# A change to a kernel

A Trainium2 kernel in Tile for eight cores. Each change is traced through the code before it is run; then its result is given, and at the end why.

## The inputs

From the reference program:

~~~python
kernel_name = 'mk_adj_resnorm_d2_adj_256_42c066'
~~~

The reference program's inputs, by name, type and shape, before any split over the cores:

~~~text
x: bfloat16 [16, 1024, 256]
adj: bfloat16 [16, 1024, 1024]
L0_gnn_W: bfloat16 [256, 256]
L0_gnn_a1: bfloat16 [256]
L0_gnn_a2: bfloat16 [256]
L0_gnn_g1: bfloat16 [1024]
L0_gnn_b1: bfloat16 [1024]
L0_gnn_g2: bfloat16 [1024]
L0_gnn_b2: bfloat16 [1024]
L0_gnn_g3: bfloat16 [256]
L0_gnn_b3: bfloat16 [256]
L1_gnn_W: bfloat16 [4, 256, 256]
L1_gnn_w1: bfloat16 [4, 256]
L1_gnn_b1: bfloat16 [4]
L1_gnn_w2: bfloat16 [4, 256]
L1_gnn_b2: bfloat16 [4]
L1_gnn_alpha: bfloat16 [4]
L1_gnn_bias: bfloat16 [4, 256]
~~~

## The kernel

This version passes the check below. Parts that the changes do not touch are left out, as marked.

~~~python
import concourse.bass as bass
import concourse.tile as tile
from concourse import mybir
from concourse.kernels.custom_comms.operand import get_peer_info
from concourse.libnrt import PhysicalAddress, logical_to_physical_core_id
from concourse.masks import make_identity
AF = mybir.ActivationFunctionType
OP = mybir.AluOpType
BF = mybir.dt.bfloat16
F32 = mybir.dt.float32
AX = mybir.AxisListType
N = 1024
NB = 2
NT = 8
F = 256
H = 4
EPS = 1e-5
BIG = 1e13
F1MAX = 36.0
def input_shard_spec():
    return {}
def exact_path(tc, ins, out, sv):
    nc = tc.nc
    V, G, S, T = nc.vector, nc.gpsimd, nc.scalar, nc.tensor
    MUL, ADD, SUB, MAX, MIN = OP.mult, OP.add, OP.subtract, OP.max, OP.min
    x, adj = ins["x"], ins["adj"]
    hd = nc.dram_tensor("hd", [16, N, F], F32)
    with tc.sbuf_pool(name="fc", bufs=1) as fc, tc.sbuf_pool(name="fw", bufs=2) as fw, tc.psum_pool(name="fp_", bufs=2) as fp:
        idb = fc.tile([128, 128], BF, name="idb")
        make_identity(nc, idb[:])
        idf = fc.tile([128, 128], F32, name="idf")
        V.tensor_copy(idf[:], idb[:])
        onf = fc.tile([128, 128], F32, name="onf")
        V.memset(onf[:], 1.0)
        mh = fc.tile([128, F], F32, name="mh")
        V.memset(mh[:], -0.5)
        def rowvec(nm, ap, n):
            t = fc.tile([128, n], BF, name=nm)
            nc.sync.dma_start(out=t[:], in_=ap.partition_broadcast(128))
            f = fc.tile([128, n], F32, name=nm + "f")
            V.tensor_copy(f[:], t[:])
            return f
# ... lines 43 to 52 left out
        om = fc.tile([128, H], F32, name="fom")
        V.tensor_scalar(om[:], al[:], -1.0, 1.0, MUL, ADD)
        W0 = fc.tile([128, 2, F], BF, name="fW0")
        nc.sync.dma_start(out=W0[:], in_=ins["L0_gnn_W"].rearrange("(ob p) f -> p ob f", p=128))
        W0T = fc.tile([128, 2, F], BF, name="fW0T")
        for kb in range(2):
            for ob in range(2):
                pt = fp.tile([128, 128], BF, name="ptb")
                T.transpose(pt[:], W0[:, ob, kb * 128 : (kb + 1) * 128], idb[:])
                V.tensor_copy(W0T[:, kb, ob * 128 : (ob + 1) * 128], pt[:])
        W1b = fc.tile([128, 2, H, F], BF, name="fW1b")
        W1 = fc.tile([128, 2, H, F], F32, name="fW1")
# ... lines 65 to 67 left out
        acc3 = fc.tile([128, 2, F], F32, name="acc3")
        V.memset(acc3[:], 0.0)
        def spread(dst, col):
            for q in range(2):
                pb = fp.tile([128, 512], F32, name="ps512")
                for k in range(4):
                    j = q * 4 + k
                    T.matmul(pb[:, k * 128 : (k + 1) * 128], col[:, j : j + 1].to_broadcast([128, 128]), idf[:], start=True, stop=True, skip_group_check=True)
                V.tensor_copy(dst[:, q * 512 : (q + 1) * 512], pb[:])
        sB = fc.tile([128, N], F32, name="sB")
        AB = fc.tile([128, N], F32, name="AB")
        DB = fc.tile([128, N], F32, name="DB")
# ... lines 80 to 82 left out
        def softmax_exp(dst, src):
            m = fw.tile([128, 2], F32, name="fm_")
            V.tensor_reduce(m[:, 0:1], src, AX.X, MAX)
            V.tensor_scalar(m[:, 0:1], m[:, 0:1], -1.0, None, MUL)
            S.activation(dst, src, AF.Exp, bias=m[:, 0:1])
            V.tensor_reduce(m[:, 1:2], dst, AX.X, ADD)
            V.reciprocal(m[:, 1:2], m[:, 1:2])
            return m[:, 1:2]
        def apply_rows(p, rhs):
            pT = fw.tile([128, NT, 128], F32, name="pT", bufs=1)
            for q in range(2):
                pb = fp.tile([128, 512], F32, name="ps512")
                for k in range(4):
                    j = q * 4 + k
                    T.transpose(pb[:, k * 128 : (k + 1) * 128], p[:, j * 128 : (j + 1) * 128], idf[:])
                V.tensor_copy(pT[:, q * 4 : q * 4 + 4, :].rearrange("p a b -> p (a b)"), pb[:])
            o = fp.tile([128, F], F32, name="po")
            for j in range(NT):
                T.matmul(o[:], pT[:, j, :], rhs[:, j, :], start=j == 0, stop=j == NT - 1)
            return o
        def elu(dst, u):
            e = fw.tile([128, F], F32, name="fe")
            V.tensor_scalar(e[:], u, 0.0, None, MIN)
            S.activation(e[:], e[:], AF.Exp)
            V.tensor_scalar(e[:], e[:], -1.0, None, ADD)
            V.tensor_tensor(dst, e[:], u, MAX)
        def layernorm(dst, v):
            st = fw.tile([128, 6], F32, name="fst")
            mv = fw.tile([128, 2], F32, name="fmv")
            V.bn_stats(st[:], v)
            V.bn_aggr(mv[:], st[:])
            V.tensor_scalar(mv[:, 1:2], mv[:, 1:2], EPS, None, ADD)
            G.tensor_tensor(mv[:, 1:2], mv[:, 1:2], mh[:, 0:1], OP.pow)
            V.tensor_scalar(dst, v, mv[:, 0:1], mv[:, 1:2], SUB, MUL)
        def rowdot(dst, a, w):
            t = fw.tile([128, F], F32, name="fdot")
            V.tensor_tensor(t[:], a, w, MUL)
            V.tensor_reduce(dst, t[:], AX.X, ADD)
        with tc.For_i(0, 16, 1) as b:
            xb = fw.tile([128, NT, F], BF, name="fxb", bufs=1)
            nc.sync.dma_start(out=xb[:], in_=x[bass.ds(b, 1)][0].rearrange("(t p) f -> p t f", p=128))
            ab = fw.tile([128, NT, N], BF, name="fab", bufs=1)
            nc.sync.dma_start(out=ab[:], in_=adj[bass.ds(b, 1)][0].rearrange("(t p) m -> p t m", p=128))
            xT = fw.tile([128, 2, N], BF, name="fxT", bufs=1)
            for t in range(NT):
                for kb in range(2):
                    pt = fp.tile([128, 128], BF, name="ptb")
                    T.transpose(pt[:], xb[:, t, kb * 128 : (kb + 1) * 128], idb[:])
                    V.tensor_copy(xT[:, kb, t * 128 : (t + 1) * 128], pt[:])
            Wh = fw.tile([128, NT, F], F32, name="fWh", bufs=1)
            ec = fw.tile([128, 2, NT], F32, name="fec")
            for t in range(NT):
                o = fp.tile([128, F], F32, name="po")
# ... lines 136 to 140 left out
            cc = fw.tile([128, NT], F32, name="fcc")
# ... lines 142 to 144 left out
            cB = fw.tile([128, N], F32, name="cB", bufs=1)
            spread(cB, cc)
            for t in range(NT):
                z = fw.tile([128, N], F32, name="fz")
                y = fw.tile([128, N], F32, name="fy")
# ... lines 150 to 156 left out
                hr = fw.tile([128, F], F32, name="fhr")
# ... lines 158 to 160 left out
                h2 = fw.tile([128, F], F32, name="fh2")
                V.tensor_tensor(h2[:], hr[:], hr[:], MUL)
                V.tensor_tensor(acc3[:, 1, :], acc3[:, 1, :], h2[:], ADD)
        tot = fp.tile([128, 512], F32, name="ps512")
        T.matmul(tot[:], onf[:], acc3[:].rearrange("p a b -> p (a b)"), start=True, stop=True)
        m3 = fc.tile([128, 2, F], F32, name="m3")
        s3 = fc.tile([128, 2, F], F32, name="s3_")
        V.tensor_scalar(m3[:].rearrange("p a b -> p (a b)"), tot[:], 1.0 / (16 * N), None, MUL)
        V.tensor_tensor(s3[:, 0, :], m3[:, 0, :], m3[:, 0, :], MUL)
        V.tensor_tensor(s3[:, 0, :], m3[:, 1, :], s3[:, 0, :], SUB)
        V.tensor_scalar(s3[:, 0, :], s3[:, 0, :], 0.0, EPS, MAX, ADD)
        G.tensor_tensor(s3[:, 0, :], s3[:, 0, :], mh[:], OP.pow)
        V.tensor_tensor(s3[:, 0, :], s3[:, 0, :], g3[:], MUL)
        V.tensor_tensor(s3[:, 1, :], s3[:, 0, :], m3[:, 0, :], MUL)
        V.tensor_tensor(s3[:, 1, :], b3[:], s3[:, 1, :], SUB)
        with tc.For_i(0, 16, 1) as b:
            xb = fw.tile([128, NT, F], BF, name="fxb", bufs=1)
            nc.sync.dma_start(out=xb[:], in_=x[bass.ds(b, 1)][0].rearrange("(t p) f -> p t f", p=128))
            ab = fw.tile([128, NT, N], BF, name="fab", bufs=1)
            nc.sync.dma_start(out=ab[:], in_=adj[bass.ds(b, 1)][0].rearrange("(t p) m -> p t m", p=128))
            hh = fc.tile([128, NT, F], F32, name="fhh")
            nc.sync.dma_start(out=hh[:], in_=hd[bass.ds(b, 1)][0].rearrange("(t p) f -> p t f", p=128))
            x1 = fc.tile([128, NT, F], F32, name="fx1")
            x1T = fc.tile([128, 2, N], F32, name="fx1T")
            acc = fc.tile([128, NT, F], F32, name="facc")
            V.memset(acc[:], 0.0)
            for t in range(NT):
                u = fw.tile([128, F], F32, name="fu")
                V.tensor_tensor(u[:], hh[:, t, :], s3[:, 0, :], MUL)
                V.tensor_tensor(u[:], u[:], s3[:, 1, :], ADD)
                v = fw.tile([128, F], F32, name="fv_")
# ... lines 192 to 194 left out
                pb = fp.tile([128, 512], F32, name="ps512")
# ... lines 196 to 198 left out
            for h in range(H):
                hs = slice(h * F, (h + 1) * F)
                ft = fc.tile([128, NT, F], F32, name="fft")
                fcx = fw.tile([128, 2, NT], F32, name="fcx")
                for t in range(NT):
                    o = fp.tile([128, F], F32, name="po")
# ... lines 205 to 211 left out
                f2B = fw.tile([128, N], F32, name="cB", bufs=1)
                spread(f2B, fcx[:, 1, :])
                for t in range(NT):
                    z = fw.tile([128, N], F32, name="fz")
                    y = fw.tile([128, N], F32, name="fy")
                    c = fw.tile([128, 1], F32, name="fcs")
# ... lines 218 to 224 left out
                    c2 = fw.tile([128, 1], F32, name="fcs2")
# ... lines 226 to 229 left out
                    u = fw.tile([128, F], F32, name="fu")
                    V.tensor_tensor(u[:], o[:], bi[:, hs], ADD)
                    V.tensor_tensor(u[:], u[:], x1[:, t, :], ADD)
                    v = fw.tile([128, F], F32, name="fv_")
                    elu(v[:], u[:])
                    V.tensor_tensor(acc[:, t, :], acc[:, t, :], v[:], ADD)
            ob = fw.tile([128, NT, F], BF, name="fob", bufs=1)
            for t in range(NT):
                v = fw.tile([128, F], F32, name="fv_")
# ... lines 239 to 241 left out
def kernel(tc, ins, outs):
    nc = tc.nc
    GRP = [list(range(8))]
    x, adj, out = ins["x"], ins["adj"], outs[0]
    import contextlib
    with contextlib.ExitStack() as outer, contextlib.ExitStack() as ctx:
# ... lines 248 to 252 left out
        l0p = l0.enter_context(tc.sbuf_pool(name="l0p", bufs=1, side="left"))
# ... lines 254 to 256 left out
        ET = mybir.EngineType
        V, G, S, T = nc.vector, nc.gpsimd, nc.scalar, nc.tensor
        MUL, ADD, SUB, MAX, MIN = OP.mult, OP.add, OP.subtract, OP.max, OP.min
        pid = nc.sync.partition_id()
        first = [pid == 0, nc.scalar.partition_id() == 0]
        def mine(ap, b):
            return ap[bass.ds(pid * 2 + b, 1)]
        xT = l0p.tile([128, 2, NB, N], BF, name="xT", tag="xT")
        aT = l0p.tile([128, 4], BF, name="aT")
        W0 = l0p.tile([128, 2, F], BF, name="W0")
# ... lines 267 to 273 left out
        prm = l0p.tile([128, 128], BF, name="prm")
        V.memset(prm[:], 0.0)
        r0 = 0
        for nm in ("L0_gnn_g1", "L0_gnn_b1", "L0_gnn_g2", "L0_gnn_b2", "L0_gnn_g3", "L0_gnn_b3"):
            n = 8 if nm[-1] in "12" else 2
            G.dma_start(out=prm[r0 : r0 + n, :], in_=ins[nm].rearrange("(r c) -> r c", c=128))
            r0 += n
        adjT = big.tile([128, NB, NT, N], BF, name="adjT")
        xn = l0b.tile([128, NB * NT, F], BF, name="xn")
        W1 = cst.tile([128, 2, H, F], BF, name="W1")
        w12 = l0p.tile([128, 2, H, F], BF, name="w12")
        hb = l0p.tile([128, 3, H], BF, name="hb")
        bias = cst.tile([128, H, F], BF, name="bias")
        def late_loads():
            q = nc.sync
            for h in range(H):
                q.dma_start(out=W1[:, :, h, :], in_=ins["L1_gnn_W"][h].rearrange("(kb p) o -> p kb o", p=128))
            for k, nm in enumerate(("L1_gnn_w1", "L1_gnn_w2")):
                q.dma_start(out=w12[:, k], in_=ins[nm].rearrange("h o -> (h o)").partition_broadcast(128).rearrange("p (h o) -> p h o", h=H))
            for k, nm in enumerate(("L1_gnn_alpha", "L1_gnn_b1", "L1_gnn_b2")):
                q.dma_start(out=hb[:, k], in_=ins[nm][:].partition_broadcast(128))
            q.dma_start(out=bias[:], in_=ins["L1_gnn_bias"].rearrange("h o -> (h o)").partition_broadcast(128).rearrange("p (h o) -> p h o", h=H))
            for b in range(NB):
                q.dma_start(out=xn[:, b * NT : (b + 1) * NT, :], in_=mine(x, b)[0].rearrange("(t p) f -> p t f", p=128))
        def load_adj(b):
            for jb in range(NT):
                nc.sync.dma_start_transpose(out=adjT[:, b, jb, :], in_=mine(adj, b)[0, :, jb * 128 : (jb + 1) * 128])
        ident = cst.tile([128, 128], BF, name="ident")
        make_identity(nc, ident[:])
        ones = cst.tile([128, 128], BF, name="ones")
        V.memset(ones[:], 1.0)
        mhalf = cst.tile([128, 16], F32, name="mhalf")
        V.memset(mhalf[:], -0.5)
        neg1 = cst.tile([128, 1], F32, name="neg1")
        V.memset(neg1[:], -1.0)
        identf = cst.tile([128, 128], F32, name="identf")
        V.tensor_copy(identf[:], ident[:])
        onesf = cst.tile([128, 128], F32, name="onesf")
        V.memset(onesf[:], 1.0)
        E3 = l0p.tile([128, NB * NT, 3], BF, name="E3")
        V.memset(E3[:, :, 0:1], 1.0)
        T3 = l0p.tile([128, NT, NB, 3], F32, name="T3")
        V.memset(T3[:, :, :, 0:1], float(N))
        def rsqrt(out_ap, in_ap, tmp):
            V.tensor_scalar(tmp, in_ap, EPS, None, ADD)
            G.tensor_tensor(out_ap, tmp, mhalf[:, 0 : in_ap.shape[-1]], OP.pow)
        def last(ap, n):
            if len(ap.shape) == 2:
                return ap.rearrange("p (t o) -> p t o", o=1).to_broadcast([ap.shape[0], ap.shape[1], n])
            return ap.rearrange("p t (b o) -> p t b o", o=1).to_broadcast([ap.shape[0], ap.shape[1], ap.shape[2], n])
        rc1 = l0p.tile([128, 8, 17], F32, name="rc1")
        rc2 = l0p.tile([128, 8, 16], F32, name="rc2")
        rc3 = l0p.tile([128, 8, 4], F32, name="rc3")
# ... lines 327 to 329 left out
        def ready(rc):
            cm = tc.collective(replica_groups=GRP, shared_outs=[rc], sems=1)
            cur.append((cm, cm.__enter__()))
        def exchange(rc, pay):
            cm, cc = cur.pop()
            cc.remote_dma_broadcast_einops(rc, pay, remote_sem=cc.sems[0], repeat="R p f -> S p R f")
            cc.wait_inc(cc.sems[0], 16, acquire=[rc])
            cm.__exit__(None, None, None)
        prmT = keep.tile([128, 36], F32, name="prmT")
        g1c, b1c, g2c, b2c = (prmT[:, 8 * k : 8 * k + 8] for k in range(4))
        g3c, b3c = prmT[:, 32:34], prmT[:, 34:36]
        v = l0p.tile([128, 2, 2], F32, name="v")
        vb = l0p.tile([128, 2, 128], BF, name="vb")
        v12 = l0p.tile([128, 2, 2], BF, name="v12")
        W0T = l0p.tile([128, 2, F], BF, name="W0T")
        Wh = l0p.tile([128, NB * NT, F], BF, name="Wh")
        eij = l0p.tile([128, NB * NT, 2], F32, name="eij")
# ... lines 347 to 349 left out
        ebc = pe.tile([128, NB, N], F32, name="ebc")
        ejp = pe.tile([128, NB * NT, 2], F32, name="ejp")
        vp = pe.tile([128, 2, 2], F32, name="vp", tag="m")
# ... lines 353 to 359 left out
        st = l0p.tile([128, NB, 2, 6], F32, name="st")
        mv = l0p.tile([128, NB, 2], F32, name="mv")
        esb = l0p.tile([128, NB, N], BF, name="esb")
        g = l0p.tile([128, NB, NT], F32, name="g")
        wtp = pe.tile([128, 2, F], BF, name="wtp", tag="tb0")
        for kb in range(2):
            for ob in range(2):
                T.transpose(wtp[:, kb, ob * 128 : (ob + 1) * 128], W0[:, ob, kb * 128 : (kb + 1) * 128], ident[:])
        S.copy(W0T[:], wtp[:])
        for b in range(NB):
# ... lines 370 to 373 left out
            for jb in range(NT):
                for kb in range(2):
                    T.matmul(ejp[:, b * NT + jb, :], xT[:, kb, b, jb * 128 : (jb + 1) * 128], v12[:, kb, :], start=b == 0 and jb == 0 and kb == 0, stop=kb == 1, skip_group_check=True)
            V.bn_aggr(mv[:, b, :], st[:, b])
            V.tensor_scalar(g[:, b, :], ejp[:, b * NT : (b + 1) * NT, 1], mv[:, b, 0:1], None, ADD)
        ready(rc1[:])
        pay1 = l0p.tile([128, 17], F32, name="pay1")
        g2s = l0p.tile([128, NB, NT], F32, name="g2s")
# ... lines 382 to 388 left out
        pt = pe.tile([128, 128], BF, name="pt", tag="m")
        T.transpose(pt[:], prm[:], ident[:])
        V.tensor_copy(prmT[:], pt[:, 0:36])
        V.tensor_copy(eij[:], ejp[:])
# ... lines 393 to 396 left out
        T2 = l0p.tile([128, NB, 2], F32, name="T2")
# ... lines 398 to 400 left out
        V.tensor_scalar(T2[:, :, 1:2], T2[:, :, 1:2], float(N), None, MUL)
        V.tensor_copy(T3[:, :, :, 1:3], T2[:].rearrange("p (o b) c -> p o b c", o=1).to_broadcast([128, NT, NB, 2]))
        S.copy(esb[:, 1, :], ebc[:, 1, :])
        for t2 in range(NT):
            wp = pe.tile([128, 2, F], F32, name="wp", tag=f"tb{t2 % 2}")
            for k in range(2):
                t = t2 * 2 + k
                b, jb = divmod(t, NT)
                for kb in range(2):
                    T.matmul(wp[:, k, :], xT[:, kb, b, jb * 128 : (jb + 1) * 128], W0T[:, kb, :], start=k == 0 and kb == 0, stop=kb == 1, skip_group_check=True)
            S.copy(Wh[:, t2 * 2 : t2 * 2 + 2, :], wp[:])
        s1 = keep.tile([128, 17], F32, name="s1")
        V.tensor_reduce(s1[:], rc1[:].rearrange("p r f -> p f r"), AX.X, ADD)
        V.tensor_scalar(s1[:], s1[:], 1.0 / 16, None, MUL)
        var1 = l0p.tile([128, 8], F32, name="var1")
        tmp8 = l0p.tile([128, 8], F32, name="tmp8")
        sj = keep.tile([128, 8], F32, name="sj")
        cj = l0p.tile([128, NT, NB], F32, name="cj")
        V.tensor_tensor(tmp8[:], s1[:, 0:8], s1[:, 0:8], MUL)
        V.tensor_tensor(var1[:], s1[:, 8:16], tmp8[:], SUB)
        V.tensor_scalar(var1[:], var1[:], s1[:, 16:17], 0.0, ADD, MAX)
        rsqrt(sj[:], var1[:], tmp8[:])
        V.tensor_tensor(cj[:], ej, last(s1[:, 0:8], NB), SUB)
        V.tensor_tensor(sj[:], sj[:], g1c, MUL)
        V.tensor_tensor(cj[:], cj[:], last(sj[:], NB), MUL)
        ss = l0p.tile([128, 8], F32, name="ss")
# ... lines 427 to 429 left out
        rs = l0p.tile([128, 8], F32, name="rs")
        th = l0p.tile([128, NT, NB], F32, name="th")
        thb = l0p.tile([128, NT, NB], BF, name="thb")
# ... lines 433 to 436 left out
        for b in range(NB):
            tbs.append(wk.tile([128, N], BF, name="tbs", tag="tbs"))
            for q in range(2):
                tb = pe.tile([128, 512], F32, name="tb", tag=f"tb{q}")
                for k in range(4):
                    jb = q * 4 + k
                    T.matmul(tb[:, k * 128 : (k + 1) * 128], thb[:, jb, b : b + 1].to_broadcast([128, 128]), ident[:], start=True, stop=True, skip_group_check=True)
                S.copy(tbs[b][:, q * 512 : (q + 1) * 512], tb[:])
        s2j = l0p.tile([128, 8], F32, name="s2j")
        c2 = l0p.tile([128, NT, NB], F32, name="c2")
        V.tensor_scalar(s2j[:], sj[:], 0.2, None, MUL)
        V.tensor_scalar(c2[:], cj[:], 0.2, None, MUL)
        L = big.tile([128, NB, NT, N], BF, name="L")
        zts = {}
        zz = Pp.tile([128, NT, N], BF, name="P")
        def lz(k):
            b, jb = divmod(k, NT)
            zts[k] = zz[:, k, :] if k < 8 else wk.tile([128, N], BF, name="zt", tag="zt", bufs=3)
            S.activation(zts[k][:], esb[:, b, :], AF.Identity, bias=c2[:, jb, b : b + 1], scale=s2j[:, jb : jb + 1])
        def lzp(k):
            b, jb = divmod(k, NT)
            zts[k] = wk.tile([128, N], BF, name="zt", tag="zt", bufs=3)
            G.tensor_scalar(zts[k][:], L[:, b, jb, :], 0.2, 0.0, MUL, ADD)
        def lz1(k, eng):
            b, jb = divmod(k, NT)
            eng.tensor_scalar(L[:, b, jb, :], esb[:, b, :], sj[:, jb : jb + 1], cj[:, jb, b : b + 1], MUL, ADD)
        def lmax(k):
            b, jb = divmod(k, NT)
            V.tensor_tensor(L[:, b, jb, :], L[:, b, jb, :], zts[k][:], MAX)
        pos = l0p.tile([128, 3, 8], F32, name="pos")
        CL = l0p.tile([128, NT, NB, 2], F32, name="CL")
        CQ = l0p.tile([128, NT, NB, 3], F32, name="CQ")
        KT = l0p.tile([128, NT, NB, 3], F32, name="KT")
        K2 = l0p.tile([128, 2, NT], F32, name="K2")
        scj = l0p.tile([128, NT, NB], F32, name="scj")
# ... lines 472 to 481 left out
        Sp = pe.tile([128, NT, NB, 3], F32, name="Sp", tag="m")
        npool = 0
        for b in range(NB):
            for ib in range(NT):
                t = b * NT + ib
                M = wk.tile([128, N], BF, name="M", tag="M", bufs=3)
                V.tensor_scalar(M[:], tbs[b][:], eij[:, t, 0:1], None, OP.is_lt)
                for jb in range(NT):
                    T.matmul(Sp[:, jb, b, :], M[:, jb * 128 : (jb + 1) * 128], E3[:, t, :], start=ib == 0 and jb == 0 and b == 0, stop=ib == NT - 1, skip_group_check=True)
                if b == 0 and ib == 0:
                    V.tensor_tensor(KT[:, :, :, 0:2], CL[:], T3[:, :, :, 0:2], MUL)
# ... lines 493 to 505 left out
        pay2 = l0p.tile([128, 2, NT], F32, name="pay2")
# ... lines 507 to 519 left out
        s2 = l0p.tile([128, 2, NT], F32, name="s2")
        V.tensor_reduce(s2[:].rearrange("p s t -> p (s t)"), rc2[:].rearrange("p r f -> p f r"), AX.X, ADD)
        Aj = keep.tile([128, NT], F32, name="Aj")
        Dj = keep.tile([128, NT], F32, name="Dj")
        t8b = l0p.tile([128, NT], F32, name="t8b")
        t8c = l0p.tile([128, NT], F32, name="t8c")
        V.tensor_scalar(s2[:, 0, :], s2[:, 0, :], 1.0 / (5 * 16 * N), None, MUL)
        V.tensor_tensor(t8b[:], s2[:, 0, :], s2[:, 0, :], MUL)
        V.scalar_tensor_tensor(t8b[:], s2[:, 1, :], 1.0 / (25 * 16 * N), t8b[:], MUL, SUB)
        V.tensor_scalar(t8b[:], t8b[:], 0.0, None, MAX)
        rsqrt(Aj[:], t8b[:], t8c[:])
# ... lines 531 to 536 left out
        V.tensor_tensor(Dj[:], Aj[:], s2[:, 0, :], MUL)
        V.tensor_tensor(Dj[:], b2c, Dj[:], SUB)
        pe_ctx.__exit__(None, None, None)
        h0 = l0b.tile([128, NB * NT, F], BF, name="h0")
        h0s = l0p.tile([128, NB * NT, F], BF, name="h0s", tag="xT")
        rden0 = l0p.tile([128, NB * NT], F32, name="rden0")
        emp = cst.tile([128, NB * NT], F32, name="emp")
        fm = cst.tile([128, 35], F32, name="fm")
        pay3 = l0p.tile([128, 4], F32, name="pay3")
        hbf = cst.tile([128, 3, H], F32, name="hbf")
        oma = cst.tile([128, H], F32, name="oma")
        b12 = cst.tile([128, 1, H], F32, name="b12")
        wf = l0p.tile([128, 2, 2, H], F32, name="wf")
        wf12 = cst.tile([128, 2, 2, H], BF, name="wf12")
        W1a = cst.tile([128, 2, H, F], BF, name="W1a")
        pa_ctx = tc.psum_pool(name="pa", bufs=1)
        pa = pa_ctx.__enter__()
        dps = pa.tile([128, NB * NT], F32, name="dps")
        nps = [pa.tile([128, 2, F], F32, name=f"n{k}") for k in range(7)]
        def evac(b, k, bank):
            sl = slice(b * NT + 2 * k, b * NT + 2 * k + 2)
            if b == 0 or k % 2 == 0:
                V.tensor_tensor(h0[:, sl, :], bank[:], last(rden0[:, sl], F), MUL)
            else:
                for q in range(2):
                    S.activation(h0[:, b * NT + 2 * k + q, :], bank[:, q, :], AF.Copy, scale=rden0[:, b * NT + 2 * k + q : b * NT + 2 * k + q + 1])
        def sq(b, k):
            sl = slice(b * NT + 2 * k, b * NT + 2 * k + 2)
            (V if b else G).tensor_tensor(h0s[:, sl, :], h0[:, sl, :], h0[:, sl, :], MUL)
        extra = []
        for kb in range(2):
# ... lines 568 to 570 left out
        scr = l0p.tile([128, F], BF, name="scr")
        def do_E(b):
            for jb in range(NT):
                S.activation(L[:, b, jb, :], adjT[:, b, jb, :], AF.Exp)
        def do_extra(n):
            for _ in range(n):
                if extra:
                    kb, q, h = extra.pop(0)
                    V.scalar_tensor_tensor(scr[:], W1[:, kb, h, :], 1.0, w12[:, q, h, :], MUL, MUL, accum_out=wf[:, kb, q, h : h + 1])
        V.tensor_copy(hbf[:], hb[:])
        V.tensor_scalar(oma[:], hbf[:, 0], -1.0, 1.0, MUL, ADD)
        V.tensor_tensor(b12[:, 0], hbf[:, 1], hbf[:, 2], ADD)
        for kb in range(2):
            for h in range(H):
                G.tensor_scalar(W1a[:, kb, h, :], W1[:, kb, h, :], hbf[:, 0, h : h + 1], 0.0, MUL, ADD)
        bankmap = ([0, 1, 2, 3], [4, 5, 6, 0])
        rest = list(range(3, 16))
        for b in range(NB):
            U = Pp.tile([128, NT, N], BF, name="P")
            if b == 1:
                banks = nps[4:7] + [pa.tile([128, 2, F], F32, name="n0")]
            else:
                banks = nps[0:4]
            for jb in range(NT):
                Y = L[:, b, jb, :]
# ... lines 596 to 600 left out
                if b == 1:
                    do_extra(2 if jb >= 4 else 1)
                for ib in range(NT):
                    T.matmul(dps[:, b * NT + ib : b * NT + ib + 1], Y[:, ib * 128 : (ib + 1) * 128], ones[:, 0:1], start=jb == 0 and ib == 0 and b == 0, stop=jb == NT - 1, skip_group_check=True)
                for ib in range(NT):
                    T.matmul(banks[ib // 2][:, ib % 2, :], U[:, jb, ib * 128 : (ib + 1) * 128], Wh[:, b * NT + jb, :], start=jb == 0 and ib % 2 == 0, stop=jb == NT - 1, skip_group_check=True)
            if b == 1:
                ready(rc3[:])
            bsl = slice(b * NT, (b + 1) * NT)
            V.reciprocal(rden0[:, bsl], dps[:, bsl])
            if b == 0:
                for k in range(4):
                    evac(b, k, banks[k])
                    sq(b, k)
            else:
                do_E(0)
                for k in (0, 2, 1, 3):
# ... lines 618 to 620 left out
        sps = pa.tile([128, 4], F32, name="sps", tag="n1")
        for t in range(NB * NT):
            for q in range(4):
                src = (h0, h0s)[q // 2]
                T.matmul(sps[:, q : q + 1], src[:, t, (q % 2) * 128 : (q % 2 + 1) * 128], ones[:, 0:1], start=t == 0 and q == 0, stop=t == NB * NT - 1, skip_group_check=True)
        V.tensor_copy(pay3[:], sps[:])
        exchange(rc3[:], pay3[:])
        do_E(1)
        do_extra(4)
        dgp = pa.tile([128, NB * NT], F32, name="dgp", tag="n2")
        for t in range(NB * NT):
            b, ib = divmod(t, NT)
            for jb in range(NT):
                T.matmul(dgp[:, t : t + 1], adjT[:, b, jb, ib * 128 : (ib + 1) * 128], ones[:, 0:1], start=t == 0 and jb == 0, stop=jb == NT - 1, skip_group_check=True)
        V.tensor_copy(wf12[:], wf[:])
        s3 = l0p.tile([128, 4], F32, name="s3")
        V.tensor_reduce(s3[:], rc3[:].rearrange("p r f -> p f r"), AX.X, ADD)
        V.tensor_scalar(s3[:], s3[:], 1.0 / (16 * N), None, MUL)
        t4 = l0p.tile([128, 2], F32, name="t4")
        t4b = l0p.tile([128, 2], F32, name="t4b")
        scsh = l0p.tile([128, 4], F32, name="scsh")
        V.tensor_tensor(t4[:], s3[:, 0:2], s3[:, 0:2], MUL)
        V.tensor_tensor(t4[:], s3[:, 2:4], t4[:], SUB)
        V.tensor_scalar(t4[:], t4[:], 0.0, None, MAX)
        rsqrt(scsh[:, 0:2], t4[:], t4b[:])
        V.tensor_tensor(scsh[:, 0:2], scsh[:, 0:2], g3c, MUL)
        V.tensor_tensor(t4[:], scsh[:, 0:2], s3[:, 0:2], MUL)
        V.scalar_tensor_tensor(scsh[:, 2:4], b3c, 1.0, t4[:], ADD, SUB)
        bc3 = l0b.tile([128, 2, F], BF, name="bc3")
        bp = pa.tile([128, 512], F32, name="bp", tag="n5")
        for q in range(4):
            T.matmul(bp[:, q * 128 : (q + 1) * 128], scsh[:, q : q + 1].to_broadcast([128, 128]), identf[:], start=True, stop=True, skip_group_check=True)
        S.copy(bc3[:].rearrange("p s f -> p (s f)"), bp[:])
        V.tensor_scalar(emp[:], dgp[:], 0.0, None, OP.is_equal)
        V.tensor_tensor(fm[:, 0:16], rden0[:], dps[:], MAX)
        pa_ctx.__exit__(None, None, None)
        man.close()
        l0.close()
# ... lines 659 to 661 left out
        x1f = big.tile([128, F + NB * NT * F], BF, name="x1")
        x1 = x1f[:, F:].rearrange("p (t f) -> p t f", f=F)
        G.memset(x1f[:, 0:F], 0.0)
        x1T = big.tile([128, 2, NB, N], BF, name="x1T")
        lnst = cst.tile([128, NB * NT, 6], F32, name="lnst")
        lnmv = cst.tile([128, NB * NT, 2], F32, name="lnmv")
        rstd = cst.tile([128, NB * NT], F32, name="rstd")
        rtmp = cst.tile([128, NB * NT], F32, name="rtmp")
        nmr = cst.tile([128, NB * NT], F32, name="nmr")
        us, as_, vs = {}, {}, {}
        def ln_a(grp):
            ts_ = slice(grp * 4, grp * 4 + 4)
            us[grp] = u = wk.tile([128, 4, F], BF, name="u0", tag="tbs")
            V.tensor_tensor(u[:], h0[:, ts_, :], bc3[:, 0:1, :].to_broadcast([128, 4, F]), MUL)
            V.tensor_tensor(u[:], u[:], bc3[:, 1:2, :].to_broadcast([128, 4, F]), ADD)
            as_[grp] = a = wk.tile([128, 4, F], BF, name="a0", tag="M", bufs=3)
            S.activation(a[:], u[:], AF.Exp, bias=neg1[:])
        def ln_b(grp):
            ts_ = slice(grp * 4, grp * 4 + 4)
            u, a = us[grp], as_[grp]
            V.tensor_scalar(a[:], a[:], 1.0, None, MIN)
            V.tensor_tensor(u[:], u[:], a[:], MAX)
            vs[grp] = vv = wk.tile([128, 4, F], BF, name="vv", tag="zt", bufs=3)
            V.tensor_tensor(vv[:], u[:], xn[:, ts_, :], ADD)
            for k in range(4):
                t = grp * 4 + k
                V.bn_stats(lnst[:, t, :], vv[:, k, :])
            for k in range(4):
                t = grp * 4 + k
                V.bn_aggr(lnmv[:, t, :], lnst[:, t, :])
            V.tensor_scalar(rtmp[:, ts_], lnmv[:, ts_, 1], EPS, None, ADD)
            G.tensor_tensor(rstd[:, ts_], rtmp[:, ts_], mhalf[:, 0:4], OP.pow)
        def ln_c(grp):
            vv = vs[grp]
            ts_ = slice(grp * 4, grp * 4 + 4)
            if grp >= 2:
                V.scalar_tensor_tensor(nmr[:, ts_], lnmv[:, ts_, 0], -1.0, rstd[:, ts_], MUL, MUL)
            for k in range(4):
                t = grp * 4 + k
                if grp < 2 and k % 2:
                    V.tensor_scalar(x1[:, t, :], vv[:, k, :], lnmv[:, t, 0:1], rstd[:, t : t + 1], SUB, MUL)
                    continue
                if grp < 2:
                    V.scalar_tensor_tensor(nmr[:, t : t + 1], lnmv[:, t, 0:1], -1.0, rstd[:, t : t + 1], MUL, MUL)
                S.activation(x1[:, t, :], vv[:, k, :], AF.Identity, bias=nmr[:, t : t + 1], scale=rstd[:, t : t + 1])
            tp = lp.tile([128, 2, 512], BF, name="tp", tag="g")
            for k in range(4):
                t = grp * 4 + k
                for kb in range(2):
                    T.transpose(tp[:, kb, k * 128 : (k + 1) * 128], x1[:, t, kb * 128 : (kb + 1) * 128], ident[:])
            b, ih = divmod(grp, 2)
            S.copy(x1T[:, :, b, ih * 512 : (ih + 1) * 512], tp[:])
        r12 = cst.tile([128, NB * NT, 2, H], F32, name="r12")
        rdE = cst.tile([128, NB * NT], F32, name="rdE")
        cE = cst.tile([128, H, NB * NT], F32, name="cE")
        outt = x1
        PIECES = [(0, 0, 8), (1, 0, 2), (1, 2, 2), (1, 4, 2), (1, 6, 2)]
        rec = [nc.dram_tensor(f"rec{k}", [8, 128, n * F + (F if k == 0 else 0)], BF) for k, (_, _, n) in enumerate(PIECES)]
        ald = nc.dram_tensor("ald", [NB, H, N], BF)
        fx, al, VW, VT, vwd, ev = {}, {}, {}, {}, {}, {}
        def do_f2(b):
            f2p = lp.tile([128, NT, 2, H], F32, name="f2p", tag="g")
            for jb in range(NT):
                for kb in range(2):
                    T.matmul(f2p[:, jb].rearrange("p q h -> p (q h)"), x1T[:, kb, b, jb * 128 : (jb + 1) * 128], wf12[:, kb].rearrange("p q h -> p (q h)"), start=kb == 0 and jb == 0, stop=kb == 1, skip_group_check=True)
            f2b = l1a.tile([128, NT, H], F32, name="f2b")
            V.tensor_tensor(f2b[:], f2p[:, :, 1, :], b12[:].to_broadcast([128, NT, H]), ADD)
            for q, sc in ((0, 1.0), (1, -0.8)):
                S.activation(r12[:, b * NT : (b + 1) * NT, q, :], f2b[:], AF.Exp, scale=sc)
            V.tensor_reduce(fm[:, 32 + b : 33 + b], f2p[:, :, 0, :], AX.XY, MAX)
            a4 = l1a.tile([H, N], BF, name="a4")
            for ih in range(2):
                fa = lp.tile([H, 512], F32, name="fa", tag="g")
                for kb in range(2):
                    T.matmul(fa[:], wf12[:, kb, 0, :], x1T[:, kb, b, ih * 512 : (ih + 1) * 512], start=kb == 0, stop=kb == 1)
                S.activation(a4[:, ih * 512 : (ih + 1) * 512], fa[:], AF.Exp, scale=0.8)
            nc.sync.dma_start(out=ald[b], in_=a4[:])
        def do_alpha(b, h):
            al[b, h] = l1a.tile([128, N], BF, name="al", bufs=3)
            nc.sync.dma_start(out=al[b, h][:], in_=ald[b, h].partition_broadcast(128))
        def do_fts(b, hf):
            hs = (hf * 2, hf * 2 + 1)
            for h in hs:
                fx[b, h] = l1a.tile([128, NT, 257], BF, name="fx", bufs=4)
                G.tensor_copy(fx[b, h][:, :, 256], r12[:, b * NT : (b + 1) * NT, 0, h])
            for jb in range(NT):
                t = b * NT + jb
                fp = lp.tile([128, 2, F], F32, name="fp", tag="g")
                for kb in range(2):
                    T.matmul(fp[:].rearrange("p a b -> p (a b)"), x1T[:, kb, b, jb * 128 : (jb + 1) * 128], W1a[:, kb, hf * 2 : hf * 2 + 2, :].rearrange("p a b -> p (a b)"), start=kb == 0, stop=kb == 1)
                for k, h in enumerate(hs):
                    S.activation(fx[b, h][:, jb, 0:256], fp[:, k, :], AF.Copy, scale=r12[:, t, 0, h : h + 1])
        def do_VT(b):
            dE = lp.tile([128, NT], F32, name="dE", tag="g")
            for jb in range(NT):
                for ib in range(NT):
                    T.matmul(dE[:, ib : ib + 1], L[:, b, jb, ib * 128 : (ib + 1) * 128], ones[:, 0:1], start=jb == 0 and ib == 0, stop=jb == NT - 1, skip_group_check=True)
            bsl = slice(b * NT, (b + 1) * NT)
            V.reciprocal(rdE[:, bsl], dE[:])
            V.tensor_tensor(fm[:, 16 + b * NT : 16 + (b + 1) * NT], rdE[:, bsl], dE[:], MAX)
            if b == 1:
                V.tensor_scalar(fm[:, 32:34], fm[:, 32:34], F1MAX, 1e30, OP.is_gt, MUL)
                V.tensor_reduce(fm[:, 34:35], r12[:].rearrange("p t q h -> p (t q h)"), AX.X, MAX)
                bad = cst.tile([128, 2], F32, name="bad")
                badb = cst.tile([128, 1], BF, name="badb")
                V.tensor_reduce(bad[:, 0:1], fm[:], AX.X, MAX)
                V.tensor_scalar(bad[:, 1:2], bad[:, 0:1], BIG, -1.0, OP.is_le, MUL)
                V.tensor_scalar(badb[:], bad[:, 1:2], 1.0, None, ADD)
                fx["bad"] = badb
            for h in range(H):
                V.tensor_scalar(cE[:, h, bsl], emp[:, bsl], hbf[:, 0, h : h + 1], oma[:, h : h + 1], MUL, ADD)
                V.tensor_tensor(cE[:, h, bsl], cE[:, h, bsl], rdE[:, bsl], MUL)
            VT[b] = l1a.tile([128, 2, N], BF, name="VT", bufs=2)
            for ih in range(2):
                for fb in range(2):
                    vp_ = lp.tile([128, 512], F32, name="vp_", tag="g")
                    for jb in range(NT):
                        T.matmul(vp_[:], x1[:, b * NT + jb, fb * 128 : (fb + 1) * 128], L[:, b, jb, ih * 512 : (ih + 1) * 512], start=jb == 0, stop=jb == NT - 1)
                    if fb and b:
                        V.tensor_copy(VT[b][:, fb, ih * 512 : (ih + 1) * 512], vp_[:])
                    else:
                        S.copy(VT[b][:, fb, ih * 512 : (ih + 1) * 512], vp_[:])
        def do_VW(b, h):
            VW[b, h] = l1b.tile([128, NT, F], BF, name="VW", bufs=3)
            for i2 in range(NT // 2):
                fp = lp.tile([128, 2, F], F32, name="fp", tag="g")
                for k in range(2):
                    ib = i2 * 2 + k
                    for kb in range(2):
                        T.matmul(fp[:, k, :], VT[b][:, kb, ib * 128 : (ib + 1) * 128], W1[:, kb, h, :], start=k == 0 and kb == 0, stop=kb == 1, skip_group_check=True)
                    t = b * NT + ib
                    if b and h >= 2:
                        V.scalar_tensor_tensor(VW[b, h][:, ib, :], fp[:, k, :], cE[:, h, t : t + 1], x1[:, t, :], MUL, ADD)
                    else:
                        ev[b, h] = S.activation(VW[b, h][:, ib, :], fp[:, k, :], AF.Copy, scale=cE[:, h, t : t + 1])
            if not (b and h >= 2):
                G.dma_start(out=VW[b, h][:], in_=x1[:, b * NT : (b + 1) * NT, :], accum_op=ADD)
            vwd[b, h] = G.dma_start(out=VW[b, h][:], in_=bias[:, h : h + 1, :].to_broadcast([128, NT, F]), accum_op=ADD)
        Pt = {}
        def do_P(b, h):
            if (b, h) in ((0, 2), (1, 1)):
                P = L[:, 0]
            elif (b, h) == (1, 2):
                P = L[:, 1]
            else:
                P = Pp.tile([128, NT, N], BF, name="P")
            Pt[b, h] = P
            for jb in (7, 0, 6, 1, 5, 2, 3, 4):
                t = b * NT + jb
                V.tensor_scalar(P[:, jb, :], al[b, h][:], r12[:, t, 1, h : h + 1], None, MAX)
                eng = G if jb >= 5 else V
                eng.tensor_tensor(P[:, jb, :], P[:, jb, :], adjT[:, b, jb, :], MUL)
        accs, fr = {}, {}
        def do_B(b, h, t0=0, nt=NT):
            P = Pt[b, h]
            if h == 0 and t0 == 0:
                accs[b] = l1b.tile([128, NT, F], BF, name="acc", bufs=1)
            acc = accs[b]
            gs = min(nt, 4)
            for g0 in range(t0, t0 + nt, gs):
                u1f = l1b.tile([128, 4, F], BF, name="u1", bufs=3)
                u1 = u1f[:, 0:gs, :]
                for ib0 in range(g0, g0 + gs, 2):
                    np_ = lpn.tile([128, 2, 512], F32, name="np_")
                    rdn = cst.tile([128, 2], F32, name="rdn", bufs=4)
# ... lines 827 to 836 left out
                eef = l1b.tile([128, 4, F], BF, name="ee", bufs=3)
# ... lines 838 to 840 left out
                if h == 0:
                    V.tensor_tensor(acc[:, isl, :], ee, u1, MAX)
                else:
                    V.tensor_tensor(ee, ee, u1, MAX)
                    if h == H - 1 or b == 1:
                        V.tensor_tensor(acc[:, isl, :], acc[:, isl, :], ee, ADD)
                    else:
                        G.dma_start(out=acc[:, isl, :], in_=ee, accum_op=ADD)
                if h == H - 1:
                    ts_ = slice(b * NT + g0, b * NT + g0 + gs)
                    fvf = l1b.tile([128, 4, F], F32, name="fv", bufs=2)
                    fv = fvf[:, 0:gs, :]
                    V.scalar_tensor_tensor(fv, acc[:, isl, :], 1.0 / H, x1[:, ts_, :], MUL, ADD)
                    fr["fv0", g0] = fvf
        def ln0(g0, behind):
            fv = fr["fv0", g0]
            ts_ = slice(g0, g0 + 4)
            for k in range(4):
                V.bn_stats(lnst[:, g0 + k, :], fv[:, k, :])
            for k in range(4):
                V.bn_aggr(lnmv[:, g0 + k, :], lnst[:, g0 + k, :])
            V.tensor_scalar(rtmp[:, ts_], lnmv[:, ts_, 1], EPS, None, ADD)
            G.tensor_tensor(rstd[:, ts_], rtmp[:, ts_], mhalf[:, 0:4], OP.pow)
            V.scalar_tensor_tensor(nmr[:, ts_], lnmv[:, ts_, 0], -1.0, rstd[:, ts_], MUL, MUL)
            for k in range(4):
                t = g0 + k
                a = S.activation(outt[:, t, :], fv[:, k, :], AF.Identity, bias=nmr[:, t : t + 1], scale=rstd[:, t : t + 1])
                tc.add_manual_dep(a.ins, behind.ins.name, mybir.DependencyInfo(mybir.DependencyClass.NoSync, mybir.DependencyReason.DATA), reason="evacuations first")
        SEQ = [(h, p) for p in range(4) for h in (1, 2, 3)]
        LAST = len(SEQ) - 1
        def s_pe(s):
            h, p = SEQ[s]
            np_ = lpn.tile([128, 2, 512], F32, name="np_")
            fr["np", s] = np_
            for k in range(2):
                ib = 2 * p + k
                for jb in range(NT):
                    T.matmul(np_[:, k, 0:257], Pt[1, h][:, jb, ib * 128 : (ib + 1) * 128], fx[1, h][:, jb, :], start=jb == 0, stop=jb == NT - 1)
        def s_r(s):
            np_ = fr["np", s]
            rdn = cst.tile([128, 2], F32, name="rdn", bufs=4)
            fr["rdn", s] = rdn
            V.tensor_scalar(rdn[:], np_[:, :, 256], 1e-30, None, MAX)
            V.reciprocal(rdn[:], rdn[:])
        def s_a(s):
            h, p = SEQ[s]
            u1 = l1b.tile([128, 4, F], BF, name="u1", bufs=3)[:, 0:2, :]
            fr["u", s] = u1
            np_, rdn = fr["np", s], fr["rdn", s]
            for k in range(2):
                if s == LAST:
                    V.scalar_tensor_tensor(u1[:, k, :], np_[:, k, 0:256], rdn[:, k : k + 1], VW[1, h][:, 2 * p + k, :], MUL, ADD)
                else:
                    S.activation(u1[:, k, :], np_[:, k, 0:256], AF.Copy, scale=rdn[:, k : k + 1])
        def s_d(s):
            h, p = SEQ[s]
            u1 = fr["u", s]
            V.tensor_tensor(u1[:], u1[:], VW[1, h][:, 2 * p : 2 * p + 2, :], ADD)
        def s_x(s):
            ee = l1b.tile([128, 4, F], BF, name="ee", bufs=3)[:, 0:2, :]
            fr["e", s] = ee
            if s == LAST:
                for k in range(2):
                    S.activation(ee[:, k, :], fr["u", s][:, k, :], AF.Exp)
            else:
                S.activation(ee[:], fr["u", s][:], AF.Exp)
        def s_e(s):
            h, p = SEQ[s]
            ee, u1, acc = fr["e", s], fr["u", s], accs[1][:, 2 * p : 2 * p + 2, :]
            V.tensor_scalar(ee[:], ee[:], 1.0, -1.0, MIN, ADD)
            V.tensor_tensor(ee[:], ee[:], u1[:], MAX)
            if h == 1 or h == 2 and p < 3:
                G.tensor_scalar(ee[:], ee[:], 1.0 / H, 0.0, MUL, ADD)
                G.tensor_tensor(fr["fv", p][:], fr["fv", p][:], ee[:], ADD)
        def s_v0():
            for p in range(4):
                if p % 2 == 0:
                    fr["fvf", p // 2] = l1b.tile([128, 4, F], F32, name="fv", bufs=2)
                fv = fr["fvf", p // 2][:, (p % 2) * 2 : (p % 2) * 2 + 2, :]
                fr["fv", p] = fv
                G.tensor_scalar(fv[:], accs[1][:, 2 * p : 2 * p + 2, :], 1.0 / H, 0.0, MUL, ADD)
                G.tensor_tensor(fv[:], fv[:], x1[:, NT + 2 * p : NT + 2 * p + 2, :], ADD)
        def s_v(s):
            h, p = SEQ[s]
            fv, ee = fr["fv", p], fr["e", s]
            for k in range(2) if s == LAST else (slice(0, 2),):
                V.scalar_tensor_tensor(fv[:, k, :], ee[:, k, :], 1.0 / H, fv[:, k, :], MUL, ADD)
        def s_f(s):
            h, p = SEQ[s]
            fv = fr["fv", p]
            t = NT + 2 * p
            for k in range(2):
                V.bn_stats(lnst[:, t + k, :], fv[:, k, :])
            for k in range(2):
                V.bn_aggr(lnmv[:, t + k, :], lnst[:, t + k, :])
            ts_ = slice(t, t + 2)
            V.tensor_scalar(rtmp[:, ts_], lnmv[:, ts_, 1], EPS, None, ADD)
            G.tensor_tensor(rstd[:, ts_], rtmp[:, ts_], mhalf[:, 0:2], OP.pow)
        def s_n(p, split, eng=S):
            t = NT + 2 * p
            ts_ = slice(t, t + 2)
            fv = fr["fv", p]
            if eng is S:
                V.scalar_tensor_tensor(nmr[:, ts_], lnmv[:, ts_, 0], -1.0, rstd[:, ts_], MUL, MUL)
            for k in range(2):
                if k == 0 and split or eng is V:
                    fr["last"] = V.tensor_scalar(outt[:, t + k, :], fv[:, k, :], lnmv[:, t + k, 0:1], rstd[:, t + k : t + k + 1], SUB, MUL)
                else:
                    S.activation(outt[:, t + k, :], fv[:, k, :], AF.Identity, bias=nmr[:, t + k : t + k + 1], scale=rstd[:, t + k : t + k + 1])
        def tail():
# ... lines 951 to 978 left out
            s_f(LAST)
            s_n(3, True)
            send(4)
        gat = []
        def send(p):
# ... lines 984 to 987 left out
            for arm in tc.SwitchCoreId([ET.Pool], n=128):
# ... lines 989 to 991 left out
                if r or p == 0:
                    cc.remote_dma(
                        rec[p][r],
                        x1f[:, 0 if p == 0 else F + (b * NT + t0) * F : F + (b * NT + t0 + nt) * F],
                        remote_sem=cc.sems[p],
                        pid=info.peer_pid,
# ... lines 998 to 1000 left out
                if r == 0:
                    n = sum(get_peer_info(q, arm.pa).peer_dma_mask.bit_count() for q in peers[(1 if p else 0) :])
                    cc.wait_inc(cc.sems[p], n, acquire=[rec[p][(1 if p else 0) :]])
            if p == 0:
                with nc.allow_non_contiguous_dma(reason="one flag a core"):
# ... lines 1006 to 1013 left out
            if nt > 2:
                for r in range(1, 8):
                    dmas.append(
                        nc.sync.dma_start(
                            out=out[r * 2 + b, rows].rearrange("(t p) f -> p t f", p=128),
                            in_=rec[p][r][:, (F if p == 0 else 0) :].rearrange("p (t f) -> p t f", f=F),
                            cond=first[0],
                        )
                    )
            else:
                for t in range(nt):
                    dmas.append(
# ... lines 1026 to 1031 left out
            if b == 0:
                for r, dma in enumerate(dmas):
                    tc.add_manual_dep(dma.ins, vwd[1, 1 if r < 1 else 3].ins.name, mybir.DependencyInfo(mybir.DependencyClass.Sync, mybir.DependencyReason.DATA), reason="stores behind loads")
        flb = cst.tile([1, 8], BF, name="flb")
        flf = cst.tile([1, 1], F32, name="flf")
        fli = cst.tile([1, 1], mybir.dt.int32, name="fli")
        V.memset(flb[:], 0.0)
        ln_a(0)
        ln_a(1)
        ln_b(0)
        ln_b(1)
        ln_c(0)
        ln_c(1)
        do_f2(0)
        do_alpha(0, 0)
        do_alpha(0, 1)
        ln_a(2)
        ln_a(3)
        do_VT(0)
        ln_b(2)
        do_P(0, 0)
        ln_b(3)
        do_fts(0, 0)
        ln_c(2)
        ln_c(3)
        l0r.close()
        l1b = ctx.enter_context(tc.sbuf_pool(name="l1b", bufs=1, side="right"))
# ... lines 1059 to 1073 left out
        do_fts(1, 0)
        do_VT(1)
        do_P(1, 0)
        do_B(0, 3)
# ... lines 1078 to 1086 left out
        bps = lp.tile([128, 1], F32, name="bps", tag="g")
        T.matmul(bps[:], ones[:], fx["bad"][:], start=True, stop=True)
        V.tensor_copy(x1f[:, 0:1], bps[:])
        V.tensor_copy(flb[:, 0:1], bps[0:1, :])
# ... lines 1091 to 1100 left out
        tc.add_manual_dep(i1.ins, fr["last"].ins.name, mybir.DependencyInfo(mybir.DependencyClass.NoSync, mybir.DependencyReason.DATA), reason="after the last piece")
# ... lines 1102 to 1107 left out
~~~

## The check

Each version is built for the chip and then run in the instruction-level simulator with its race detector on. The run must end, and the outputs must be finite and agree with the reference within bounds. A version can fail by a data race, a semaphore race, a deadlock, NaN or inf, wrong values, a read of memory that it has not written, or a refusal by the build. The simulator fills memory that was never written with NaN and refuses most reads of bytes that still belong to an earlier tile. Tile gives a tile its slot at its first write; tiles of one tag take their slots in the order in which the code first writes them, while other ready work may be reordered; a deadlock over slots is found when the kernel is built.

## Change 1, to the kernel above

~~~diff
--- before.py
+++ after.py
@@ -638,18 +638,20 @@
         V.tensor_scalar(s3[:], s3[:], 1.0 / (16 * N), None, MUL)
         t4 = l0p.tile([128, 2], F32, name="t4")
         t4b = l0p.tile([128, 2], F32, name="t4b")
-        scsh = l0p.tile([128, 4], F32, name="scsh")
+        scsh = l0p.tile([128, 2], F32, name="scsh")
+        scb = l0p.tile([128, 4], BF, name="scb")
         V.tensor_tensor(t4[:], s3[:, 0:2], s3[:, 0:2], MUL)
         V.tensor_tensor(t4[:], s3[:, 2:4], t4[:], SUB)
         V.tensor_scalar(t4[:], t4[:], 0.0, None, MAX)
         rsqrt(scsh[:, 0:2], t4[:], t4b[:])
         V.tensor_tensor(scsh[:, 0:2], scsh[:, 0:2], g3c, MUL)
         V.tensor_tensor(t4[:], scsh[:, 0:2], s3[:, 0:2], MUL)
-        V.scalar_tensor_tensor(scsh[:, 2:4], b3c, 1.0, t4[:], ADD, SUB)
+        V.tensor_copy(scb[:, 0:2], scsh[:, 0:2])
+        V.scalar_tensor_tensor(scb[:, 2:4], b3c, 1.0, t4[:], ADD, SUB)
         bc3 = l0b.tile([128, 2, F], BF, name="bc3")
         bp = pa.tile([128, 512], F32, name="bp", tag="n5")
         for q in range(4):
-            T.matmul(bp[:, q * 128 : (q + 1) * 128], scsh[:, q : q + 1].to_broadcast([128, 128]), identf[:], start=True, stop=True, skip_group_check=True)
+            T.matmul(bp[:, q * 128 : (q + 1) * 128], scb[:, q : q + 1].to_broadcast([128, 128]), ident[:], start=True, stop=True, skip_group_check=True)
         S.copy(bc3[:].rearrange("p s f -> p (s f)"), bp[:])
         V.tensor_scalar(emp[:], dgp[:], 0.0, None, OP.is_equal)
         V.tensor_tensor(fm[:, 0:16], rden0[:], dps[:], MAX)
@@ -672,8 +674,9 @@
         def ln_a(grp):
             ts_ = slice(grp * 4, grp * 4 + 4)
             us[grp] = u = wk.tile([128, 4, F], BF, name="u0", tag="tbs")
-            V.tensor_tensor(u[:], h0[:, ts_, :], bc3[:, 0:1, :].to_broadcast([128, 4, F]), MUL)
-            V.tensor_tensor(u[:], u[:], bc3[:, 1:2, :].to_broadcast([128, 4, F]), ADD)
+            eng = G if grp == 1 else V
+            eng.tensor_tensor(u[:], h0[:, ts_, :], bc3[:, 0:1, :].to_broadcast([128, 4, F]), MUL)
+            eng.tensor_tensor(u[:], u[:], bc3[:, 1:2, :].to_broadcast([128, 4, F]), ADD)
             as_[grp] = a = wk.tile([128, 4, F], BF, name="a0", tag="M", bufs=3)
             S.activation(a[:], u[:], AF.Exp, bias=neg1[:])
         def ln_b(grp):
@@ -751,7 +754,7 @@
                     T.matmul(fp[:].rearrange("p a b -> p (a b)"), x1T[:, kb, b, jb * 128 : (jb + 1) * 128], W1a[:, kb, hf * 2 : hf * 2 + 2, :].rearrange("p a b -> p (a b)"), start=kb == 0, stop=kb == 1)
                 for k, h in enumerate(hs):
                     S.activation(fx[b, h][:, jb, 0:256], fp[:, k, :], AF.Copy, scale=r12[:, t, 0, h : h + 1])
-        def do_VT(b):
+        def do_dE(b):
             dE = lp.tile([128, NT], F32, name="dE", tag="g")
             for jb in range(NT):
                 for ib in range(NT):
@@ -759,6 +762,7 @@
             bsl = slice(b * NT, (b + 1) * NT)
             V.reciprocal(rdE[:, bsl], dE[:])
             V.tensor_tensor(fm[:, 16 + b * NT : 16 + (b + 1) * NT], rdE[:, bsl], dE[:], MAX)
+        def do_VT(b):
             if b == 1:
                 V.tensor_scalar(fm[:, 32:34], fm[:, 32:34], F1MAX, 1e30, OP.is_gt, MUL)
                 V.tensor_reduce(fm[:, 34:35], r12[:].rearrange("p t q h -> p (t q h)"), AX.X, MAX)
@@ -1039,8 +1043,10 @@
         ln_a(0)
         ln_a(1)
         ln_b(0)
+        do_dE(0)
+        do_dE(1)
+        ln_c(0)
         ln_b(1)
-        ln_c(0)
         ln_c(1)
         do_f2(0)
         do_alpha(0, 0)
~~~

### Trace

1. The diff, in order.
 - Hunk 1 (bc3 chain): `scsh` shrinks from [128, 4] to [128, 2] F32. New `scb` is [128, 4] BF in `l0p`. A copy fills `scb[:, 0:2]`, the shift goes to `scb[:, 2:4]`, and the four matmuls into `bp` (tag `n5`) take `scb` and `ident` in place of `scsh` and `identf`.
 - Hunk 2 (`ln_a`): for `grp == 1` the two `tensor_tensor` instructions on `u` (tag `tbs`) move from V to G.
 - Hunk 3: the head of `do_VT` (the `dE` matmuls, `bsl`, `rdE`, the `fm` columns) becomes `do_dE(b)`.
 - Hunk 4: `def do_VT(b):` now stands after the `fm` write.
 - Hunk 5 (call order): `do_dE(0)` and `do_dE(1)` are called after `ln_b(0)`; `ln_c(0)` now comes before `ln_b(1)`.

2. Hunk 1, writers. Is each column of `scb` written before its matmul? `V.tensor_copy(scb[:, 0:2], scsh[:, 0:2])` follows the multiplication by `g3c`, and `V.scalar_tensor_tensor(scb[:, 2:4], ...)` fills columns 2 and 3. For q = 0 the matmul reads column 0, for q = 3 column 3. All four are written. `scsh[:, 2:4]` has no reader left: `t4` reads `scsh[:, 0:2]` only.

3. Hunk 1, legality and values. Both matmul operands are now bf16 in SBUF: stationary `scb[:, q : q + 1].to_broadcast([128, 128])`, moving `ident` [128, 128] BF, filled by `make_identity`. The output is 128 fp32 columns per q, 512 in all, 2048 bytes, one bank. Each quarter is overwritten with `start=True, stop=True`, so cleared bits of the earlier quarters lose nothing. Does the bf16 rounding cost accuracy? `bc3` is BF already; rounding before a product with 1.0 and sums with 0.0 gives the same bf16 number as rounding after. The values in `bc3` are unchanged. Space in `l0p` moves by a few bytes per partition.

4. Hunk 2. Trip `ln_a(1)`: `ts_` = 4..8, `u` is [128, 4, 256] BF. GpSimd reads `h0`, `bc3` and `u`, all in SBUF, so the Trainium skill's ban on PSUM for GpSimd (PSUM page) is not touched. The second G instruction reads what the first wrote, a dependency on the tile `u` for which Tile adds the wait; the skill's warning concerns partitions that a different core wrote. Tile adds the semaphore from G to the `S.activation` that reads `u`. `eng` is a local of `ln_a`. Arithmetic is the same add and multiply. Only speed changes.

5. Hunk 5, order of `ln_c(0)` and `ln_b(1)`. `ln_c(0)` reads `vs[0]`, `lnmv[:, 0:4]`, `rstd[:, 0:4]`, all made in `ln_b(0)`. `ln_b(1)` takes the second `vv` of tag `zt` with 3 slots, and needs `us[1]` and `as_[1]`, made in `ln_a(1)`. Nothing in `ln_c(0)` comes from `ln_b(1)`, and no slot wait turns round, since the `zt` allocations of the two groups fit in 3 slots.

6. Hunk 3, sources of the early sums. `do_dE(1)` now runs before `do_f2(0)`. It reads `L[:, 1, jb, ...]`; who wrote that? `do_E(1)` did, with `S.activation(L[:, b, jb, :], adjT[:, b, jb, :], AF.Exp)`, before the `l0` pools close. `L[:, 0]` came from `do_E(0)`. Later `do_P(0, 2)` and others overwrite L, but in code after these reads. `dE` for b = 0 and then b = 1 takes tag `g` of `lp`; each is read by two V instructions that need nothing later, so a slot frees itself. `rdE` 0:8 and 8:16 and `fm` 16:24 and 24:32 are all written.

7. Accumulation in `dE`. For jb = 0, ib = 0 `start` is true; columns 1 to 7 find clear bits and overwrite; at jb = 7 all columns are complete. The bank belongs to one tile, so no other group's clear lands inside. Closed by `start=jb == 0 and ib == 0`.

8. Hunk 4, names in the rest of `do_VT`. It uses `b`, `fx`, `cE`, `emp`, `hbf`, `oma`, `rdE`, `VT`, `x1`, `L` and `bsl`. The line `bsl = slice(b * NT, (b + 1) * NT)` was a local of `do_VT` and now stands in `do_dE`. No printed line of the new `do_VT` assigns it. Does Python then stop with a name error? `do_VT` is nested in `kernel`, and `kernel` itself assigns `bsl` in its attention loop: `for b in range(NB): ... bsl = slice(b * NT, (b + 1) * NT)`, just before `V.reciprocal(rden0[:, bsl], dps[:, bsl])`. The name resolves to that variable. The last trip has b = 1, so it holds slice(8, 16) from then on; no printed line assigns it again in `kernel`'s scope.

9. `do_VT(0)` run by hand. For h = 0: `V.tensor_scalar(cE[:, h, bsl], emp[:, bsl], ...)` writes `cE[:, 0, 8:16]` from `emp[:, 8:16]`, then multiplies by `rdE[:, 8:16]`, which `do_dE(1)` has written. For h = 3 the same holds for `cE[:, 3, 8:16]`. Columns 0:8 are written for no head. `do_VT(1)`: b = 1, `bsl` is slice(8, 16), and the same columns are rewritten with the same values, correct for batch 1. So `cE[:, :, 0:8]` has no writer in the whole printed kernel; before the change `do_VT(0)` wrote it.

10. Who reads `cE[:, h, 0:8]`? `do_VW(0, h)`: t = 0 * 8 + ib, and since b is 0 the branch is `S.activation(VW[b, h][:, ib, :], fp[:, k, :], AF.Copy, scale=cE[:, h, t : t + 1])`. First trip i2 = 0, k = 0: column 0 of head h. Middle trip i2 = 2, k = 0: column 4. Last trip i2 = 3, k = 1: column 7. All unwritten. `cE` is allocated under its own name in `cst`, so its bytes hold the simulator's NaN fill. The calls of `do_VW(0, h)` are in left-out lines, but batch 0's terms pass through `VW[0, h]` in `do_B`, and `vwd` is filled only in `do_VW`.

11. Does something hide it? If the read went through, the scale would multiply every element, giving NaN in `VW[0, h]`; the accumulating DMAs would add `x1` and `bias` to it and leave it NaN. The `bad` flag comes from `fm`, which holds no `cE`, so it chooses nothing here. No line overwrites the columns first. The fault meets every core and every schedule.

12. Weighing. The bf16 operands, the G instructions, the call order and the early denominators all close. What remains is `bsl`, which silently binds to the outer slice(8, 16), leaving `cE[:, :, 0:8]` unwritten and then read as the scale in `do_VW(0, h)`. The first event is the read of memory never written; NaN in the results is the nearest rival label. The forecast is failure by such a read.

Verdict before the run: it reads memory that it has not written, or goes out of bounds (chance of passing: 3 in 100).

### Result

The version read memory that it had not written, or went out of bounds.

~~~text
concourse.bass_interp.WorkerFailure: Worker process crashed during simulation: 1 (exit code 1), 2 (exit code 1), 3 (exit code 1), 4 (exit code 1), 5 (exit code 1), 6 (exit code 1), 7 (exit code 1), 8 (exit code 1)
Worker 1 raised RuntimeError: Attempt to read data for sbuf tensor cE_1296 (id: 122) accessed memory that's uninitialized
(The other workers' errors are in this exception's `raised`, and on stderr.)
~~~

## Trying a fix

Steps 8 to 10 found this fault: the uninitialized sbuf tensor `cE_1296` in the message is the `cE` whose columns 0:8 no call writes, because `bsl` in `do_VT` binds to the outer slice(8, 16). A repair can give `do_VT` its own `bsl` for each b.

~~~diff
--- before.py
+++ after.py
@@ -764,4 +764,5 @@
             V.tensor_tensor(fm[:, 16 + b * NT : 16 + (b + 1) * NT], rdE[:, bsl], dE[:], MAX)
         def do_VT(b):
+            bsl = slice(b * NT, (b + 1) * NT)
             if b == 1:
                 V.tensor_scalar(fm[:, 32:34], fm[:, 32:34], F1MAX, 1e30, OP.is_gt, MUL)
~~~

With its own `bsl`, `do_VT(0)` writes `cE[:, :, 0:8]` for all four heads and `do_VT(1)` writes 8:16, so every scale in `do_VW` is initialized. The line adds no instruction or tile. What remains is a second fault that the crash hid: the early `dE` tiles in tag `g`, the two G instructions in `ln_a(1)`, or the bf16 `scb` path. The trace closes each, and steps 3 to 7 hold, so a pass is likely. Chance of passing: 91 in 100.

The patched version passed the check.

The pass confirms that the wrong slice was the only fault this check reported. The patch cures it and adds no instruction of its own and no wait by hand; every part of the change stays. The `cE` loop could instead move into `do_dE`, where `bsl` is local. The early denominators, the G instructions and the bf16 `scb` passed together, none tested alone, and the patched version was not run on a chip.

## Why change 1 failed

The rule that decides is the checker's, shown at work in the message: most reads of bytes never written are refused, this one of `cE` among them. The wrong slice comes from Python's scoping and the code. Before the change, `do_VT` assigned its own `bsl` on each call, which hid the variable of `kernel`.

By the code a chip would be harmed too: the products that `do_VW(0, h)` puts into `VW[0, h]` would be scaled by whatever those SBUF bytes held (not run).

The trace in hindsight. The forecast was right and the cause is the real one. Step 8 decided it, by finding where the name resolves; steps 9 and 10 followed it to the unwritten columns and their reader, and these three steps hold.

Steps 10 and 11 rested on left-out calls of `do_VW` and on partly left-out lines of `do_B`. The message settles that `cE` was read unwritten, but not which instruction read it. The patched version clears the other edits on the simulator only.

To carry over. When a nested Python function is split in two, check each local name left in the second half: if an enclosing function or the module assigns the same name, it resolves silently to that variable, with the value it holds at the call, here the slice of the last batch, which is wrong for batch 0.
